# A change to a kernel

A Trainium2 kernel in raw Bass. Each change is traced through the code before it is run; then its result is given, and at the end why.

## The inputs

From the reference program:

~~~python
kernel_name = 'mk_gnn_resnorm_d2_gnn_r32_75f28a'
~~~

The reference program's inputs, by name, type and shape:

~~~text
x: float32 [3125, 128]
src: int32 [100000]
dst: int32 [100000]
edge_type_16: int32 [100000]
edge_weight: float32 [100000]
L0_gnn_W: float32 [128, 128]
L0_gnn_b: float32 [128]
L0_gnn_gamma: float32 [128]
L0_gnn_beta: float32 [128]
L1_gnn_W_rel: float32 [3, 16, 128, 128]
L1_gnn_b_rel: float32 [3, 128]
L1_gnn_W_loop: float32 [3, 128, 128]
L1_gnn_W_gat: float32 [3, 128, 128]
L1_gnn_attn_l: float32 [3, 4, 32]
L1_gnn_attn_r: float32 [3, 4, 32]
L1_gnn_b_gat: float32 [3, 128]
L1_gnn_W_fuse: float32 [256, 128]
L1_gnn_b_fuse: float32 [128]
L1_gnn_W_gate: float32 [129, 128]
L1_gnn_b_gate: float32 [128]
~~~

## The kernel

This version passes the check below. Parts that the changes do not touch are left out, as marked.

~~~python
import numpy as np
import concourse.bass as bass
from concourse import mybir
from contextlib import ExitStack
F32 = mybir.dt.float32
I32 = mybir.dt.int32
BF16 = mybir.dt.bfloat16
F16 = mybir.dt.float16
ALU = mybir.AluOpType
ACT = mybir.ActivationFunctionType
AX = mybir.AxisListType.X
D = 128
N = 3125
E = 100000
R = 16
H = 4
DH = D // H
L = 3
P = 125
TILES = E // P
KT = 4
PASSES = TILES // KT
NP = 5
TS = NP * KT
RING = (0, 1, 2, 0, 1)
SUPERS = PASSES // NP
W = 20
RC = R * W
HC = H * W
CH = 500
CHUNKS = -(-N // CH)
NPAD = CHUNKS * CH
CT = CH // P
CH2 = CT * D
PARTS = 3
SPLIT = D + H
ROW = SPLIT + PARTS * D // 2
SLOTS = TS // CT
LOOPED = (CHUNKS - 1) // 2 * 2
ER_EARLY = 2
LOOPED_ROWS = SLOTS // 2 * 2
SR = 100
SC = E // SR
SK = SC // P
HK = SK // 2
NR = -(-N // W)
FAR = 1.0e30
NONE = -1.0e28
WIDE = 60.0
WEIGHT_LOADS = 13 + 2 * L
EMPTY = 1.0e-37
OUT_PARTS = ((0, 8), (8, 16), (16, N // P))
EPS = 1e-5
SLOPE = 0.2
def spread(ap, dim, n):
    ap = ap.unsqueeze(dim)
    shape = list(ap.shape)
    shape[dim] = n
    return ap.broadcast_to(shape)
def chunks(engine, looped):
    with engine.Fori(0, looped // 2) as two:
        for b in range(2):
            yield engine.snap(two * 2 + b), CT, b
    for c in range(looped, CHUNKS):
        yield c, min(CT, N // P - c * CT), c % 2
def build(nc, x, src, dst, etype, eweight, w0, b0, gamma, beta, wrel, brel, wloop, wgat,
          attnl, attnr, bgat, wfuse, bfuse, wgate, bgate, out, tables, x1_dram, most_dram):
    ctx = ExitStack()
    with ctx:
        def sb(name, shape, dt=F32):
            return ctx.enter_context(nc.sbuf_tensor(name, shape, dt))
        def psum(name, shape):
            return ctx.enter_context(nc.psum_tensor(name, shape, F32))
        def sem(name):
            return ctx.enter_context(nc.semaphore(name))
        ident = sb("ident", [128, 128])
        ones = sb("ones", [128, 128])
        mean_w = sb("mean_w", [128, 128])
        iota = sb("iota", [128, 160])
        pidx_i = sb("pidx_i", [128, 1], I32)
        pidx = sb("pidx", [128, 1])
        eps = sb("eps", [128, 1])
        wrel_sb = sb("wrel_sb", [128, R, D])
        wloop_sb = sb("wloop_sb", [128, L, D])
        wgat_sb = sb("wgat_sb", [128, L, D])
        wfuse_sb = sb("wfuse_sb", [128, 2, D])
        wgate_sb = sb("wgate_sb", [128, D])
        w0t = sb("w0t", [128, D])
        cols = sb("cols", [128, 8 + 2 * L])
        GAMMA, BETA, BFUSE, BGATE, WTW, GB, TW = range(7)
        BREL, BGAT = 8, 8 + L
        centre = sb("centre", [128, 2, D])
        row_w = sb("row_w", [128, SPLIT])
        wl = sb("wl", [128, L, H])
        wr = sb("wr", [128, L, H])
        wr_b = sb("wr_b", [128, H, P])
        dst_t = sb("dst_t", [P, TILES])
        ety_t = sb("ety_t", [P, TILES])
        src_t = sb("src_t", [P, TILES + TS], I32)
        gmin0 = sb("gmin0", [P, PASSES])
        gbase = sb("gbase", [P, PASSES])
        base_i = sb("base_i", [P, SUPERS, 8], I32)
        rounds_f = sb("rounds_f", [P, 2])
        rounds_i = sb("rounds_i", [P, 1], I32)
        er_b = sb("er_b", [128, H, NPAD])
        acc = sb("acc", [128, 3, NPAD])
        h_t = sb("h_t", [128, NPAD])
        el_all = sb("el_all", [P, CHUNKS * CT, H])
        gmx = sb("gmx", [P, H])
        idx = sb("idx", [P, 2, TS], I32)
        rows = sb("rows", [P, TS, ROW])
        var = sb("var", [P, 3, CHUNKS * CT])
        rows_b = rows[:, :, :].bitcast(BF16)
        rel = sb("rel", [P, 3, KT, RC], BF16)
        wts = sb("wts", [P, 3, KT, HC])
        agg_flat = sb("agg_flat", [128, 5 * CH])
        agg = agg_flat[:, 0:NP * (RC + HC)].rearrange("p (a c) -> p a c", a=NP)
        part = sb("part", [128, 3, NP * W])
        ld = sb("ld", [P, TILES])
        iota16 = sb("iota16", [P, RC], F16)
        far = sb("far", [P, TS, W])
        relkey = sb("relkey", [P, TILES])
# ... lines 123 to 132 left out
        el_wide = small[:, 110:111].bitcast(I32)
        head_of, win_of = small[0:HC, 40:40 + H], small[0:HC, 50:50 + W]
        most_col, most_rhs = small[0:HC, 100:101], small[0:HC, 75:75 + W]
        most_el = acc[0:H, 0, :]
        iota_i = agg_flat[:, 0:RC].bitcast(I32)
        stage = [agg_flat[:, i * CH:(i + 1) * CH] for i in range(5)]
        staged = [sb("staged", [128, CH]), stage[0]]
        er_flat = er_b[:, :, :].rearrange("p a b -> p (a b)")
# ... lines 141 to 149 left out
        bank = [banks[:, i, :] for i in range(8)]
        pair = [banks[0:P, k:k + 2, :].rearrange("p b (t c) -> p (b t) c", c=512 // 2) for k in (4, 6)]
        s = {}
        def S(name):
            if name not in s:
                s[name] = sem(name)
            return s[name]
# ... lines 157 to 159 left out
        WRITES = (-(-CHUNKS // 2), CHUNKS // 2)
# ... lines 161 to 237 left out
        def _(pool):
            nc.gpsimd.iota(iota_i, [[1, RC]], base=0, channel_multiplier=0).then_inc(S("iotas"), 1)
            nc.gpsimd.iota(pidx_i[:, :], [[0, 1]], base=0, channel_multiplier=1).then_inc(S("iotas"), 1)
            nc.gpsimd.memset(ones[:, :], 1.0).then_inc(S("ones_set"), 1)
            nc.gpsimd.memset(mean_w[:, :], 1.0 / D).then_inc(S("ones_set"), 1)
            nc.gpsimd.memset(eps[:, :], EPS).then_inc(S("passes_done"), NP)
# ... lines 244 to 252 left out
            def restart(done):
                pool.nop(nofuse=True)
                pool.dma_reset(gather_sems)
                pool.sem_clear(gather_sems)
                pool.sem_inc(S(done), 1)
            for stage_no in range(L + 1):
# ... lines 259 to 307 left out
                def stage_features(c, tiles, b, n, source, ready, count):
                    pool.wait_ge(S(ready), count)
                    pool.wait_ge(S("rows_major"), n + 1)
                    pool.nop(nofuse=True)
                    nc.gpsimd.tensor_copy(staged[b][:, 0:tiles * P], source[:, bass.ds(c * CH, tiles * P)]
                                          ).then_inc(S("staged"), 1)
# ... lines 314 to 322 left out
                if stage_no < L:
                    nc.gpsimd.memset(acc[:, 0:2, :], 0.0)
                    nc.gpsimd.memset(acc[:, 2, :], EMPTY).then_inc(S("sums_cleared"), 1)
                    pool.wait_ge(S("rows_major"), k0 + CHUNKS + 2)
                    nc.gpsimd.memset(agg_flat[:, :], 0.0).then_inc(S("zeros_set"), 1)
        @block.tensor
        def _(pe):
            def mm(o, a, b, start=True, stop=True):
                return nc.tensor.matmul(o, a, b, start=start, stop=stop)
            pe.wait_ge(S("ident_set"), 1)
# ... lines 333 to 344 left out
            for k in range(4):
                t = mm(bank[2][0:P, k * SR:(k + 1) * SR], ones[0:SR, 0:P],
                       seq_f[2][:, k * SR:(k + 1) * SR])
            t.then_inc(S("spans_spread"), 1)
# ... lines 349 to 352 left out
            t.then_inc(S("loops_transposed"), 1)
            mm(bank[6][:, 0:L], wfuse_sb[:, 0, :], cols[:, BREL:BREL + L], True, False)
            mm(bank[6][:, 0:L], wfuse_sb[:, 1, :], cols[:, BGAT:BGAT + L], False, True).then_inc(S("biases_fused"), 1)
            pe.wait_ge(S("w0_scaled"), 1)
            mm(bank[3][:, D:2 * D], centre[:, 0, :], w0t[:, :]).then_inc(S("w0_folded"), 1)
            mm(bank[7][0:P, 0:D], stage[3][:, D:D + P], stage[4][:, 0:D]).then_inc(S("beta_row"), 1)
            pe.wait_ge(S("loops_kept"), 1)
            for l in range(L):
                m = mm(bank[0][:, l * D:(l + 1) * D], stage[2][:, l * D:(l + 1) * D], wfuse_sb[:, 0, :])
            m.then_inc(S("loops_fused"), 1)
            pe.wait_ge(S("weight_rows"), 1)
            mm(bank[4][:, 0:1], ones[0:SR, :], small[0:SR, 8:9]).then_inc(S("weight_total"), 1)
            pe.wait_ge(S("rounds_set"), 1)
            wide = pe.alloc_register("wide")
            rounds = pe.value_load(rounds_i[0:1, 0:1], min_val=1, max_val=NR)
            def rows_product(n, tiles, b, width, w):
                pe.wait_ge(S("staged"), n + 1)
                pe.wait_ge(S("pair_kept"), n + 1)
                for k in range(tiles):
                    t = mm(pair[b][:, k, 0:width], staged[b][:, k * P:(k + 1) * P], w)
                t.then_inc(S("rows_major"), 1)
            def spread_er(c, tiles, l):
                width = tiles * P + (W if tiles < CT else 0)
                for h in range(H):
                    pe.wait_ge(S("er_kept"), (c + l * CHUNKS) * H + (h + 1))
                    mm(bank[6 + h % 2][0:P, 0:width], wr_b[:, h, :], h_t[:, bass.ds(c * CH, width)]
                       ).then_inc(S("er_major"), 1)
            def project(stage_no, qa):
                pe.wait_ge(S("agg_kept"), qa * NP + 2 * stage_no)
                pe.wait_ge(S("part_ready"), qa + stage_no)
                for r in range(R):
                    mm(bank[4][:, 0:NP * W], wrel_sb[:, r, :], agg[:, :, r * W:(r + 1) * W],
                       r == 0, r == R - 1)
                for h in range(H):
                    m = mm(bank[5][h * DH:(h + 1) * DH, 0:NP * W],
                           wgat_sb[:, stage_no - 1, h * DH:(h + 1) * DH],
                           agg[:, :, RC + h * W:RC + (h + 1) * W])
                m.then_inc(S("projected"), 1)
            for stage_no in range(L + 1):
                if stage_no:
                    pe.wait_ge(wrel_loaded, 16 * stage_no)
                    l = stage_no - 1
                    pe.wait_ge(S("pair_kept"), (stage_no + 1) * CHUNKS + 2)
                    pe.nop(nofuse=True)
                    with pe.Fori(0, ER_EARLY) as c:
                        spread_er(c, CT, l)
                    pe.wait_ge(S("el_max"), stage_no)
                    nc.tensor.transpose(bank[5][0:2 * H, 0:P], small[0:P, 0:2 * H], ident[0:P, 0:P]
                                        ).then_inc(S("el_max_t"), 1)
                    pe.wait_ge(S("el_diag"), stage_no)
                    mm(bank[2][0:P, 0:2 * H], ones[0:2 * H, 0:P], small[0:2 * H, 20:20 + 2 * H]
                       ).then_inc(S("el_max_b"), 1)
                    l = stage_no - 1
                    with pe.Fori(ER_EARLY, CHUNKS - 1) as c:
                        spread_er(c, CT, l)
                    spread_er(CHUNKS - 1, N // P - (CHUNKS - 1) * CT, l)
                    pe.wait_ge(S("el_wide_set"), stage_no)
                    pe.nop(nofuse=True)
                    pe.load(wide, el_wide[0:1, :])
                    with pe.If_eq(wide, 1):
                        pe.wait_ge(S("er_kept"), CHUNKS * H * stage_no + 2)
                        with pe.Fori(0, rounds) as j:
                            with pe.Fori(0, PASSES) as g:
                                pe.wait_ge(S(f"most_cols{l}"), j * PASSES + (g + 2))
                                nc.tensor.transpose(bank[7][0:HC, 0:P], mwin_f[:, 0, :], ident[0:P, 0:P]
                                                    ).then_inc(S(f"most_turned{l}"), 1)
                                pe.wait_ge(S(f"most_spread{l}"), j * PASSES + (g + 1))
                                mm(bank[2][0:H, 0:W], head_of, most_rhs).then_inc(S(f"most_heads{l}"), 1)
                        pe.wait_ge(S(f"most_kept{l}"), rounds * PASSES)
                        pe.wait_ge(S(f"most_restarted{l}"), rounds + 1)
                        pe.nop(nofuse=True)
                    pe.wait_ge(S("zeros_set"), stage_no)
                    for k in (RING[3], RING[4], 3):
                        m = mm(bank[k][:, 0:RC + HC], ones[:, :], agg_flat[:, 0:RC + HC])
                    m.then_inc(S("banks_zeroed"), 1)
                with pe.Fori(0, rounds) as j:
                    pe.wait_ge(S("restarted"), j + (1 if stage_no == 0 else rounds * stage_no + 1))
                    pe.nop(nofuse=True)
                    with pe.Fori(0, SUPERS) as sp_no:
                        q = pe.snap((rounds * stage_no + j) * SUPERS + sp_no)
                        if stage_no == 0:
                            pe.wait_ge(S("hits_set"), q + 1)
                            pe.wait_ge(S("sum_kept"), q + 1)
                            for i in range(NP):
                                pe.wait_ge(gathered[i], (sp_no + 1) * (16 * KT))
                                for t in range(KT):
                                    m = mm(bank[0][:, i * W:(i + 1) * W], rows[:, i * KT + t, 0:D],
                                           far[:, i * KT + t, :], t == 0, t == KT - 1)
                                m.then_inc(S("passes_done"), 1)
                        else:
                            qa = pe.snap((rounds * (stage_no - 1) + j) * SUPERS + sp_no)
                            for i in range(NP):
                                pe.wait_ge(gathered[i], (sp_no + 1) * (16 * KT))
                                pe.wait_ge(S("onehots"), qa * NP + (i + 1))
                                pe.wait_ge(S("agg_kept"), qa * NP + (2 * (stage_no - 1) + (1, 2, 2, 3, 4)[i]))
                                for t in range(KT):
                                    for k in range(PARTS):
                                        c0 = 2 * SPLIT + k * D
                                        mm(bank[RING[i]][:, 0:RC], rows_b[:, i * KT + t, c0:c0 + D],
                                           rel[:, RING[i], t, :], t == 0 and k == 0, t == KT - 1 and k == PARTS - 1)
                                pe.wait_ge(S("weights_set"), qa * NP + (i + 2))
                                for t in range(KT):
                                    mm(bank[RING[i]][:, RC:RC + HC], rows[:, i * KT + t, 0:D],
                                       wts[:, RING[i], t, :], t == 0, t == KT - 1)
                                if i == 0:
                                    pe.wait_ge(S("den_kept"), qa + stage_no)
                                for t in range(KT):
                                    m = mm(bank[3][:, i * HC:(i + 1) * HC], ones[0:P, :],
                                           wts[:, RING[i], t, :], t == 0, t == KT - 1)
                                m.then_inc(S("passes_done"), 1)
                                if i == 0:
                                    project(stage_no, qa)
                if stage_no:
                    project(stage_no, pe.snap(rounds * (SUPERS * stage_no)))
                if stage_no == 0:
                    for c, tiles, b in chunks(pe, LOOPED):
                        rows_product(c, tiles, b, 2 * D, centre[:, :, :].rearrange("p a d -> p (a d)"))
                    for c in range(CHUNKS):
                        last = min((c + 1) * CT, N // P)
                        pe.wait_ge(S("x1_rows"), 1 + [last <= b for _, b in OUT_PARTS].index(True))
                        if c >= 2:
                            pe.wait_ge(S("h_set"), c - 1)
                        for k in range(c * CT, last):
                            t = nc.tensor.transpose(bank[c % 2][:, (k - c * CT) * P:(k - c * CT + 1) * P],
                                                    normed_rows[:, k, :], ident[0:P, 0:P])
                        t.then_inc(S("x1_turned"), 1)
                else:
                    l = stage_no - 1
                    pe.wait_ge(S("sums_ready"), stage_no + 1)
                    pe.nop(nofuse=True)
                    for c, tiles, b in chunks(pe, LOOPED):
                        n = c + l * CHUNKS
                        width = tiles * P
                        cc = bass.ds(c * CH, width)
                        pe.wait_ge(S("h_set"), n + CHUNKS)
                        mm(bank[1][:, 0:width], wfuse_sb[:, 0, :], acc[:, 0, cc], True, False)
                        mm(bank[1][:, 0:width], wloop_sb[:, l, :], h_t[:, cc], False, False)
                        pe.wait_ge(S("branches"), n + 1)
                        mm(bank[1][:, 0:width], wfuse_sb[:, 1, :], acc[:, 1, cc], False, True).then_inc(S("fused"), 1)
                    if l == 0:
                        for c, tiles, b in chunks(pe, LOOPED):
                            width = tiles * P
                            pe.wait_ge(S("gate_in"), c + 1)
                            pe.wait_ge(S("gate_set"), c + 1)
                            mm(bank[2][:, 0:width], wgate_sb[:, :], acc[:, 0, bass.ds(c * CH, width)]
                               ).then_inc(S("gated"), 1)
                for c, tiles, b in chunks(pe, LOOPED):
# ... lines 500 to 505 left out
        def _(dve):
            v = nc.vector
            def linker(name, base=0):
                n = [0]
                def link(ins):
                    n[0] += 1
                    ins.then_inc(S(name), 1)
                    dve.wait_ge(S(name), base + n[0])
                return link
# ... lines 515 to 534 left out
            for a in range(3):
                for half in range(2):
                    dve.wait_ge(S("edges_transposed"), 2 * a + half + 1)
                    o = dsts[a][:, 0:TILES].rearrange("p (t k) -> p k t", k=SK)[:, half * HK:(half + 1) * HK, :]
                    i_ = bank[half][0:P, 0:HK * SR].rearrange("p (k t) -> p k t", t=SR)
                    ins = v.tensor_scalar(o, i_, scale[a], None, ALU.mult)
                    ins.then_inc(S("edges_tiled"), 1)
            dve.wait_ge(S("edges_tiled"), 6)
            for k, c in enumerate((0, 1, 4, 5)):
# ... lines 544 to 546 left out
            for k in range(4):
                o = (gmin0[:, :], gspan)[k // 2].rearrange("p (t a) -> p a t", a=2)[:, k % 2, :]
                ins = v.tensor_copy(o, bank[2][0:P, k * SR:(k + 1) * SR])
            link(ins)
            link(v.tensor_reduce(rounds_f[:, 0:1], gspan, AX, ALU.max))
            link(v.tensor_scalar(base_f[:, 0:NR], iota[0:P, 0:NR], float(W), None, ALU.mult))
# ... lines 553 to 583 left out
            for i, o in enumerate((wl, wr)):
                link(v.tensor_tensor(attn_b[i], attn_b[i], wgat_sb[:, :, :].rearrange("p l d -> p (l d)"), ALU.mult))
                ins = v.tensor_reduce(o[:, :, :].rearrange("p l h -> p (l h)"),
                                      attn_b[i].rearrange("p (g j) -> p g j", j=DH), AX, ALU.add)
                link(ins)
            wide = dve.alloc_register("wide")
            rounds = dve.value_load(rounds_i[0:1, 0:1], min_val=1, max_val=NR)
# ... lines 591 to 593 left out
            def add_part(n3, addr, name, base, done):
                lk = linker(name, base)
                for i in range(NP):
                    a = acc[:, 0:n3, bass.ds(addr[i], W)]
                    ins = v.tensor_tensor(a, a, part[:, 0:n3, i * W:(i + 1) * W], ALU.add)
                    if i < NP - 1:
                        lk(ins)
                ins.then_inc(S(done), 1)
            cur = [dve.alloc_register(f"base{i}") for i in range(NP)]
            prev = [dve.alloc_register(f"prev{i}") for i in range(NP)]
            def values(regs):
                return [dve.snap(r_, min_val=0, max_val=N) for r_ in regs]
# ... lines 606 to 622 left out
            def end_round(name, j, keyed):
                nk = 7 if keyed else 3
                v.tensor_scalar(gbase[:, :], gbase[:, :], float(W), None, ALU.add).then_inc(S(name), 1)
                dve.wait_ge(S(name), j * (nk + 1) + (nk + 1))
                dve.nop(nofuse=True)
            def find_most(l):
                lk = linker(f"most_start{l}")
                lk(v.tensor_reduce(head_of, ident[0:HC, 0:HC].rearrange("p (h w) -> p h w", w=W), AX, ALU.add))
                lk(v.tensor_reduce(win_of, ident[0:HC, 0:HC].rearrange("p (h w) -> p w h", w=W), AX, ALU.add))
                v.memset(mwin_f[0:1, 0, 0:1], 0.0).then_inc(S(f"most_cols{l}"), 1)
                lk(v.memset(most_el, -FAR))
                lk(v.tensor_copy(gbase[:, :], gmin0[:, :]))
                with dve.Fori(0, rounds) as j:
                    start_round(f"most_round{l}", j, False)
                    with dve.Fori(0, SUPERS) as sp_no:
# ... lines 638 to 646 left out
                        for i in range(NP):
# ... lines 648 to 653 left out
                            dve.wait_ge(S(f"most_turned{l}"), n + 1)
                            lk(v.tensor_reduce(most_col, bank[7][0:HC, 0:P], AX, ALU.max))
                            v.tensor_scalar(most_rhs, win_of, most_col, None, ALU.mult
                                            ).then_inc(S(f"most_spread{l}"), 1)
# ... lines 658 to 669 left out
            def sweep(stage_no, exact):
# ... lines 671 to 673 left out
                with dve.Fori(0, rounds) as j:
# ... lines 675 to 682 left out
                    with dve.Fori(0, SUPERS) as sp_no:
                        q = dve.snap((rounds * stage_no + j) * SUPERS + sp_no)
                        ql = dve.snap(j * SUPERS + sp_no)
                        dve.load(cur, base_i[0:1, bass.ds(sp_no, 1), 0:NP])
                        bases = values(cur)
                        ld_s = spread(ld[:, bass.ds(sp_no * TS, TS)], 2, W)
                        cols_w = spread(iota[0:P, 0:W], 1, TS)
                        if stage_no == 0:
                            dve.wait_ge(S("passes_done"), (q + 1) * NP)
                            v.tensor_tensor(far[:, :, :], cols_w, ld_s, ALU.is_equal
                                            ).then_inc(S("hits_set"), 1)
                            dve.wait_ge(S("sum_ready"), q + 1)
                            add_part(1, bases, "added0", ql * (NP - 1), "sum_kept")
                        else:
                            qa = dve.snap((rounds * l + j) * SUPERS + sp_no)
                            lk = linker("far_steps", qa * 2)
                            lk(v.tensor_tensor(far[:, :, :], cols_w, ld_s, ALU.not_equal))
                            lk(v.tensor_scalar(far[:, :, :], far[:, :, :], -FAR, None, ALU.mult))
                            for i in range(NP):
                                g0 = i * KT
                                lk = linker("score_steps", (qa * NP + i) * 3)
                                er_w = er_b[0:P, :, bass.ds(bases[i], W)]
                                dve.wait_ge(gathered[i], (sp_no + 1) * (16 * KT))
                                v.tensor_tensor(raw, spread(far[:, g0:g0 + KT, :], 2, H),
                                                spread(rows[:, g0:g0 + KT, D:D + H], 3, W), ALU.add)
                                most = mwin[:, 0, :, :] if exact else spread(gmx[:, :], 2, W)
                                if exact:
                                    dve.wait_ge(S(f"window_loaded{l}"), ((ql * NP) + (i + 1)) * 16)
                                lk(v.tensor_tensor(mwin[:, 0, :, :], er_w, most, ALU.add))
                                v.tensor_tensor(raw, raw, spread(er_w, 1, KT), ALU.add)
                                lk(v.scalar_tensor_tensor(out=mwin[:, 1, :, :], in0=mwin[:, 0, :, :], scalar=SLOPE,
                                                          in1=mwin[:, 0, :, :], op0=ALU.mult, op1=ALU.max))
                                if exact:
                                    v.memset(small[0:1, 131:132], 0.0).then_inc(S(f"window_used{l}"), 1)
                                dve.wait_ge(S("weights_set"), qa * NP + (i + 1))
                                lk(v.scalar_tensor_tensor(out=score_f, in0=raw_f, scalar=SLOPE, in1=raw_f,
                                                          op0=ALU.mult, op1=ALU.max))
                                v.tensor_tensor(score_f, score_f,
                                                spread(mwin[:, 1, :, :].rearrange("p h w -> p (h w)"), 1, KT),
                                                ALU.subtract).then_inc(S("scores_set"), 1)
                                dve.wait_ge(S("passes_done"), q * NP + (4, 5, 5, 6, 7)[i])
                                for t in range(KT):
                                    ins = v.tensor_scalar(rel[:, RING[i], t, :], iota16[:, :],
                                                          relkey[:, bass.ds(sp_no * TS + (g0 + t), 1)], None,
                                                          ALU.is_equal)
                                ins.then_inc(S("onehots"), 1)
                                if i == 2:
                                    addr = values(prev)
                                    dve.wait_ge(S("part_ready"), qa + (stage_no + 1))
                                    add_part(3, addr, "added", qa * (NP - 1), "part_kept")
                            for a, b in zip(prev, bases):
                                dve.reg_mov(a, b)
                    end_round("rounds_layer" if stage_no else "rounds_first", jl, stage_no > 0)
            for stage_no in range(L + 1):
                l = stage_no - 1
                if stage_no:
                    lk = linker("largest_el", (stage_no - 1) * 5)
                    dve.wait_ge(S("el_kept"), CHUNKS * stage_no)
                    els = el_all[:, 0:N // P, :].rearrange("p n h -> p h n")
                    v.tensor_reduce(small[0:P, 0:H], els, AX, ALU.max)
                    lk(v.tensor_reduce(small[0:P, 8:8 + H], els, AX, ALU.min))
                    v.tensor_scalar(small[0:P, H:2 * H], small[0:P, 8:8 + H], -1.0, None, ALU.mult
                                    ).then_inc(S("el_max"), 1)
                    dve.wait_ge(S("el_max_t"), stage_no)
                    lk(v.tensor_reduce(small[0:2 * H, 16:17], bank[5][0:2 * H, 0:P], AX, ALU.max))
                    v.tensor_scalar(small[0:2 * H, 20:20 + 2 * H], ident[0:2 * H, 0:2 * H], small[0:2 * H, 16:17],
                                    None, ALU.mult).then_inc(S("el_diag"), 1)
                    dve.wait_ge(S("el_max_b"), stage_no)
                    lk(v.tensor_copy(gmx[:, :], bank[2][0:P, 0:H]))
                    lk(v.tensor_tensor(small[0:P, 30:30 + H], gmx[:, :], bank[2][0:P, H:2 * H], ALU.add))
                    lk(v.tensor_reduce(small[0:P, 35:36], small[0:P, 30:30 + H], AX, ALU.max))
                    v.tensor_scalar(el_wide[0:P, :], small[0:P, 35:36], WIDE, None, ALU.is_gt
                                    ).then_inc(S("el_wide_set"), 1)
                    dve.wait_ge(S("sums_cleared"), stage_no)
                    dve.wait_ge(S("el_wide_set"), stage_no)
                    dve.nop(nofuse=True)
                    for r_ in prev:
                        dve.reg_mov(r_, 0)
                    dve.load(wide, el_wide[0:1, :])
                    with dve.If_eq(wide, 1):
                        find_most(l)
                if stage_no:
                    with dve.If_eq(wide, 1):
                        sweep(stage_no, True)
                    with dve.Else():
                        sweep(stage_no, False)
                else:
                    sweep(0, False)
                if stage_no:
                    qe = dve.snap(rounds * (SUPERS * stage_no))
                    addr = values(prev)
                    dve.wait_ge(S("part_ready"), qe + (stage_no + 1))
                    add_part(3, addr, "added_last", l * (NP - 1), "part_kept")
                lr = min(stage_no, L - 1)
                v.tensor_copy(row_w[:, D:SPLIT], wl[:, lr, :])
                v.tensor_copy(wr_b[:, :, :], spread(wr[:, lr, :], 2, P)).then_inc(S("sums_ready"), 1)
                def squares_sum(c, tiles, n):
                    dve.wait_ge(S("squared"), n + 1)
                    v.tensor_reduce(var[:, 0, bass.ds(c * CT, tiles)],
                                    squares[:, bass.ds(c * CH2, tiles * D)].rearrange("p (k d) -> p k d", d=D),
                                    AX, ALU.add).then_inc(S("var_set"), 1)
                def deviation(n):
                    v.tensor_scalar(var[:, 1, 0:N // P], var[:, 0, 0:N // P], 1.0 / D, None, ALU.mult).then_inc(S("var_mean"), 1)
                    dve.wait_ge(S("deviation"), n + 1)
                    v.reciprocal(var[:, 2, 0:N // P], var[:, 2, 0:N // P]).then_inc(S("var_inverse"), 1)
                    dve.wait_ge(S("var_inverse"), n + 1)
                per_node = lambda k, a=0, b=N // P: spread(var[:, k, a:b], 2, D)
                if stage_no == 0:
                    for c, tiles, b in chunks(dve, LOOPED):
                        squares_sum(c, tiles, c)
                    dve.wait_ge(S("var_set"), CHUNKS)
                    deviation(0)
                    dve.wait_ge(S("pair_kept"), CHUNKS + 2)
                    lk = linker("residual_steps")
                    lk(v.tensor_tensor(normed_rows, normed_rows, per_node(2), ALU.mult))
                    lk(v.tensor_tensor(normed_rows, normed_rows, x_rows, ALU.add))
                    lk(v.tensor_reduce(var[:, 0, 0:N // P], normed_rows, AX, ALU.add))
                    lk(v.tensor_scalar(var[:, 1, 0:N // P], var[:, 0, 0:N // P], 1.0 / D, None, ALU.mult))
                    v.tensor_tensor(normed_rows, normed_rows, per_node(1), ALU.subtract).then_inc(S("x1_centred"), 1)
                    dve.wait_ge(S("x1_squared"), 1)
                    lk(v.tensor_reduce(var[:, 0, 0:N // P], squares_rows, AX, ALU.add))
                    deviation(1)
                    for a, b in OUT_PARTS:
                        v.tensor_tensor(normed_rows[:, a:b, :], normed_rows[:, a:b, :], per_node(2, a, b), ALU.mult
                                        ).then_inc(S("x1_rows"), 1)
                else:
                    fb = l * CHUNKS
                    for c, tiles, b in chunks(dve, LOOPED):
                        cc = bass.ds(c * CH, tiles * P)
                        v.reciprocal(acc[:, 2, cc], acc[:, 2, cc]).then_inc(S("den_inverse"), 1)
                        dve.wait_ge(S("den_inverse"), c + (fb + 1))
                        v.tensor_tensor(acc[:, 1, cc], acc[:, 1, cc], acc[:, 2, cc], ALU.mult
                                        ).then_inc(S("branches"), 1)
                    if stage_no in (1, L):
                        if stage_no == L:
                            dve.wait_ge(S("x1_back"), 16)
                        for c, tiles, b in chunks(dve, LOOPED):
                            cc = bass.ds(c * CH, tiles * P)
                            dve.wait_ge(S("h_set"), c + (stage_no * CHUNKS + 1))
                            if stage_no == 1:
                                dve.wait_ge(S("gate_set"), c + 2)
                            if stage_no == 1:
                                ins = v.tensor_tensor(h_t[:, cc], h_t[:, cc], acc[:, 2, cc], ALU.mult)
                            else:
                                ins = v.tensor_tensor(h_t[:, cc], h_t[:, cc], er_b[:, 0, cc], ALU.add)
                            ins.then_inc(S("h_changed"), 1)
                if stage_no < L:
                    k0 = stage_no * CHUNKS
                    for c, tiles, b in chunks(dve, LOOPED_ROWS):
                        slot = bass.ds((c % SLOTS if isinstance(c, int) else c) * CT, tiles)
                        full = rows[:, slot, 0:D]
                        piece = [rows_b[:, slot, 2 * SPLIT + k * D:2 * SPLIT + (k + 1) * D] for k in range(PARTS)]
                        left = rest[:, 0:tiles, :]
                        lk = linker("piece_steps", (c + k0) * 2)
                        dve.wait_ge(S("pair_kept"), c + (k0 + CHUNKS + 3))
                        lk(v.tensor_tensor(left, full, piece[0], ALU.subtract))
                        v.tensor_copy(el_all[:, bass.ds(c * CT, tiles), :], rows[:, slot, D:SPLIT]
                                      ).then_inc(S("el_kept"), 1)
                        lk(v.tensor_copy(piece[1], left))
                        v.tensor_tensor(piece[2], left, piece[1], ALU.subtract).then_inc(S("table_rows"), 1)
                        dve.wait_ge(S("table_rows"), c + (k0 + 1))
                else:
                    for c, tiles, b in chunks(dve, LOOPED):
                        squares_sum(c, tiles, c + CHUNKS)
                    dve.wait_ge(S("var_set"), 2 * CHUNKS)
                    deviation(2)
                    for a, b in OUT_PARTS:
                        v.tensor_tensor(normed_rows[:, a:b, :], normed_rows[:, a:b, :], per_node(2, a, b), ALU.mult
                                        ).then_inc(S("out_rows"), 1)
        @block.scalar
        def _(act):
            a_ = nc.scalar
            act.wait_ge(S("rounds_set"), 1)
            rounds = act.value_load(rounds_i[0:1, 0:1], min_val=1, max_val=NR)
            act.wait_ge(S("passes_done"), NP)
            act.wait_ge(S("folded"), 1)
            def centred_kept(c, tiles, b, part_no):
                a_.activation(squares[:, bass.ds(c * CH2, tiles * D)].rearrange("p (k d) -> p k d", d=D),
                              pair[b][:, 0:tiles, 0:D], ACT.Square).then_inc(S("squared"), 1)
                a_.activation(normed[:, bass.ds(c * CH2, tiles * D)].rearrange("p (k d) -> p k d", d=D),
                              pair[b][:, 0:tiles, part_no * D:(part_no + 1) * D], ACT.Copy).then_inc(S("pair_kept"), 1)
            def deviation(n):
                act.wait_ge(S("var_mean"), n + 1)
                a_.activation(var[:, 2, 0:N // P], var[:, 1, 0:N // P], ACT.Sqrt, bias=eps[0:P, 0:1]).then_inc(S("deviation"), 1)
            def keep_agg(i, q):
                act.wait_ge(S("passes_done"), q * NP + (i + (NP + 1)))
                a_.activation(agg[:, i, :], bank[RING[i]][:, 0:RC + HC], ACT.Copy).then_inc(S("agg_kept"), 1)
            def keep_den(qa, stage_no):
                act.wait_ge(S("part_kept"), qa + stage_no)
                for h in range(H):
                    den = bank[3][h * DH:(h + 1) * DH, 0:NP * HC].rearrange("p (i g w) -> p i g w", g=H, w=W)
                    ins = a_.activation(part[h * DH:(h + 1) * DH, 2, :].rearrange("p (i w) -> p i w", w=W),
                                        den[:, :, h, :], ACT.Copy)
                ins.then_inc(S("den_kept"), 1)
            def keep_part(qa, stage_no):
                act.wait_ge(S("projected"), qa + stage_no)
                a_.activation(part[:, 0, :], bank[4][:, 0:NP * W], ACT.Copy)
                a_.activation(part[:, 1, :], bank[5][:, 0:NP * W], ACT.Copy).then_inc(S("part_ready"), 1)
            for stage_no in range(L + 1):
                if stage_no:
                    a_.activation(small[:, 150:151], eps[:, 0:1], ACT.Exp)
                    for c, tiles, b in chunks(act, LOOPED):
                        width = tiles * P + (W if tiles < CT else 0)
                        for h in range(H):
                            act.wait_ge(S("er_major"), (c + (stage_no - 1) * CHUNKS) * H + (h + 1))
                            a_.activation(er_b[0:P, h, bass.ds(c * CH, width)], bank[6 + h % 2][0:P, 0:width], ACT.Copy
                                          ).then_inc(S("er_kept"), 1)
                    act.wait_ge(S("banks_zeroed"), stage_no)
                with act.Fori(0, rounds) as j:
                    with act.Fori(0, SUPERS) as sp_no:
                        q = act.snap((rounds * stage_no + j) * SUPERS + sp_no)
                        if stage_no == 0:
                            act.wait_ge(S("passes_done"), (q + 2) * NP)
                            a_.activation(part[:, 0, :], bank[0][:, 0:NP * W], ACT.Copy).then_inc(S("sum_ready"), 1)
                        else:
                            qa = act.snap((rounds * (stage_no - 1) + j) * SUPERS + sp_no)
                            def exponent(i):
                                act.wait_ge(S("scores_set"), qa * NP + (i + 1))
                                a_.activation(wts[:, RING[i], :, :], score_f, ACT.Exp
                                              ).then_inc(S("weights_set"), 1)
                            keep_agg(3, q - 1)
                            exponent(0)
                            keep_agg(4, q - 1)
                            keep_den(qa, stage_no)
                            exponent(1)
                            keep_part(qa, stage_no)
                            keep_agg(0, q)
                            exponent(2)
                            keep_agg(1, q)
                            exponent(3)
                            keep_agg(2, q)
                            exponent(4)
                if stage_no:
                    qe = act.snap(rounds * (SUPERS * stage_no))
                    q = act.snap(rounds * (SUPERS * (stage_no + 1)))
                    keep_agg(3, q - 1)
                    keep_agg(4, q - 1)
                    keep_den(qe, stage_no)
                    keep_part(qe, stage_no)
                if stage_no == 0:
                    for c, tiles, b in chunks(act, LOOPED):
                        act.wait_ge(S("rows_major"), c + 3)
                        centred_kept(c, tiles, b, 1)
                    deviation(0)
                    act.wait_ge(S("x1_centred"), 1)
                    a_.activation(squares_rows, normed_rows, ACT.Square).then_inc(S("x1_squared"), 1)
                    deviation(1)
                    for c in range(CHUNKS):
                        act.wait_ge(S("x1_turned"), c + 1)
                        n = min(CH, N - c * CH)
                        a_.activation(h_t[:, c * CH:c * CH + n], bank[c % 2][:, 0:n], ACT.Copy
                                      ).then_inc(S("h_set"), 1)
                else:
                    l = stage_no - 1
                    if l == 0:
                        act.wait_ge(S("x1_saved"), 16)
                    for c, tiles, b in chunks(act, LOOPED):
                        width = tiles * P
                        cc = bass.ds(c * CH, width)
                        act.wait_ge(S("fused"), c + (l * CHUNKS + 1))
                        if l == 0:
                            a_.activation(acc[:, 0, cc], bank[1][:, 0:width], ACT.Identity,
                                          bias=cols[:, BREL + l:BREL + l + 1]).then_inc(S("gate_in"), 1)
                        a_.activation(h_t[:, cc], bank[1][:, 0:width], ACT.Relu,
                                      bias=cols[:, BREL + l:BREL + l + 1]).then_inc(S("h_set"), 1)
                    if l == 0:
                        for c, tiles, b in chunks(act, LOOPED):
                            width = tiles * P
                            act.wait_ge(S("gated"), c + 1)
                            a_.activation(acc[:, 2, bass.ds(c * CH, width)], bank[2][:, 0:width], ACT.Sigmoid,
                                          bias=cols[:, GB:GB + 1]).then_inc(S("gate_set"), 1)
                k0 = (stage_no + 1) * CHUNKS
                for c, tiles, b in chunks(act, LOOPED_ROWS):
                    if stage_no < L and isinstance(c, int) and c >= SLOTS:
                        act.wait_ge(table_written[(c - SLOTS) % 2], 16 * (stage_no * WRITES[(c - SLOTS) % 2] + 1))
                    act.wait_ge(S("rows_major"), c + (k0 + 3))
                    if stage_no < L:
                        slot = bass.ds((c % SLOTS if isinstance(c, int) else c) * CT, tiles)
                        a_.activation(rows_b[:, slot, 2 * SPLIT:2 * SPLIT + D], pair[b][:, 0:tiles, 0:D], ACT.Copy)
# ... lines 962 to 967 left out
NAMES = ["x", "src", "dst", "edge_type_16", "edge_weight", "L0_gnn_W", "L0_gnn_b", "L0_gnn_gamma", "L0_gnn_beta",
         "L1_gnn_W_rel", "L1_gnn_b_rel", "L1_gnn_W_loop", "L1_gnn_W_gat", "L1_gnn_attn_l", "L1_gnn_attn_r",
         "L1_gnn_b_gat", "L1_gnn_W_fuse", "L1_gnn_b_fuse", "L1_gnn_W_gate", "L1_gnn_b_gate"]
def kernel(**inputs):
# ... lines 972 to 975 left out
    for name in NAMES:
        a = np.ascontiguousarray(inputs[name])
        arrays[f"in_{name}"] = a
        args.append(nc.dram_tensor(f"in_{name}", a.shape, mybir.dt.from_np(a.dtype), kind="ExternalInput").ap())
    out = nc.dram_tensor("out_x", (N, D), F32, kind="ExternalOutput").ap()
    tables = [nc.dram_tensor(f"table{l}", (N, ROW), F32, kind="Internal").ap() for l in range(L)]
    x1_dram = nc.dram_tensor("x1_t", (D, NPAD), F32, kind="Internal").ap()
    most_dram = nc.dram_tensor("most_el", (H, NPAD), F32, kind="Internal").ap()
# ... lines 984 to 986 left out
~~~

## The check

Each version is built for the chip and then run in the instruction-level simulator with its race detector on. The run must end, and the outputs must be finite and agree with the reference within bounds. A version can fail by a data race, a semaphore race, a deadlock, NaN or inf, wrong values, a read of memory that it has not written, or a refusal by the build. The simulator fills memory that was never written with NaN and refuses most reads of bytes that still belong to an earlier tile.

## Change 1, to the kernel above

~~~diff
--- before.py
+++ after.py
@@ -37,7 +37,7 @@
 ROW = SPLIT + PARTS * D // 2
 SLOTS = TS // CT
 LOOPED = (CHUNKS - 1) // 2 * 2
-ER_EARLY = 2
+ER_EARLY = 3
 LOOPED_ROWS = SLOTS // 2 * 2
 SR = 100
 SC = E // SR
@@ -422,9 +422,7 @@
                         pe.wait_ge(S(f"most_restarted{l}"), rounds + 1)
                         pe.nop(nofuse=True)
                     pe.wait_ge(S("zeros_set"), stage_no)
-                    for k in (RING[3], RING[4], 3):
-                        m = mm(bank[k][:, 0:RC + HC], ones[:, :], agg_flat[:, 0:RC + HC])
-                    m.then_inc(S("banks_zeroed"), 1)
+                    pe.wait_ge(S("banks_zeroed"), stage_no)
                 with pe.Fori(0, rounds) as j:
                     pe.wait_ge(S("restarted"), j + (1 if stage_no == 0 else rounds * stage_no + 1))
                     pe.nop(nofuse=True)
@@ -753,6 +751,9 @@
                     lk(v.tensor_reduce(small[0:P, 35:36], small[0:P, 30:30 + H], AX, ALU.max))
                     v.tensor_scalar(el_wide[0:P, :], small[0:P, 35:36], WIDE, None, ALU.is_gt
                                     ).then_inc(S("el_wide_set"), 1)
+                    for k in (RING[3], RING[4], 3):
+                        ins = v.memset(bank[k][:, 0:RC + HC], 0.0)
+                    ins.then_inc(S("banks_zeroed"), 1)
                     dve.wait_ge(S("sums_cleared"), stage_no)
                     dve.wait_ge(S("el_wide_set"), stage_no)
                     dve.nop(nofuse=True)
@@ -888,6 +889,7 @@
                             a_.activation(er_b[0:P, h, bass.ds(c * CH, width)], bank[6 + h % 2][0:P, 0:width], ACT.Copy
                                           ).then_inc(S("er_kept"), 1)
                     act.wait_ge(S("banks_zeroed"), stage_no)
+                    act.wait_ge(S("zeros_set"), stage_no)
                 with act.Fori(0, rounds) as j:
                     with act.Fori(0, SUPERS) as sp_no:
                         q = act.snap((rounds * stage_no + j) * SUPERS + sp_no)
~~~

### Trace

1. Hunks in order.
 - `ER_EARLY` goes from 2 to 3. This moves chunk 2 of `spread_er` (banks 6 and 7, `er_major`, `er_kept`) ahead of the `el_max` wait.
 - TensorE: three zero matmuls into banks 0, 1 and 3 go, with their read of `agg_flat` and their `banks_zeroed` increment. A wait on `banks_zeroed` replaces them.
 - VectorE: three memsets of `bank[k][:, 0:400]`, k = 0, 1, 3, with the increment on the last.
 - ScalarE: an added wait on `zeros_set`.

2. Constants: CHUNKS = 7, CT = 4, H = 4, RC+HC = 320+80 = 400 fp32 = 1600 bytes, inside a 2 KiB bank. The Trainium skill lets VectorE write PSUM with 4-byte dtypes, and these banks are F32. The operand is legal.

3. Who last used banks 0, 1 and 3 before the memsets?
 - Before stage 1, bank 0 held the `x1_turned` transposes, read by ScalarE for `h_set`.
 - In later stages bank 1 held the `fused` sums, read by ScalarE into `h_t`. Bank 3 held the denominators, read in `keep_den`.
 - All those ScalarE reads precede its table-row activations, which raise `pair_kept`.
 - TensorE waits `pair_kept >= (stage_no + 1) * CHUNKS + 2`. That is 16 at stage 1: two initial increments plus 7 plus 7, the last chunk of stage 0.
 - Only then does it issue the matmul that raises `el_max_b`, and VectorE waits for that before the memsets. MATMULs complete in program order, and ScalarE is strict FIFO. Old readers and writers are therefore finished, at stages 1, 2 and 3 alike.

4. Can another engine touch these banks during the memsets? After `el_max_b`, TensorE runs `spread_er` for c = 3..5 and 6 into banks 6 and 7, while ScalarE reads 6 and 7. The wide branch uses banks 7 and 2. Next, TensorE stops at `pe.wait_ge(S("banks_zeroed"), stage_no)` and ScalarE at its wait of the same name. No one shares banks 0, 1 or 3 meanwhile.

5. Does one increment cover three memsets? VectorE is strict FIFO and the increment fires on completion of the third, after the earlier two. VectorE is now the sole printed incrementer, one step per stage: 1, 2, 3.

6. First consumers at stage 1, qa = 0:
 - `keep_agg(3, q-1)` reads bank 0, `keep_agg(4, q-1)` bank 1, and `keep_den` bank 3 columns 0:400. All see zeros.
 - TensorE's i = 0 matmul into bank 0 needs `agg_kept` at 1, so it follows the first read. Bank 1 needs 2. Bank 3 needs `den_kept`.
 - Every following group starts with `start=True`, so the memset's lack of effect on written bits leaves no stale accumulation.

7. The removed matmuls also chained `agg_flat`: the GpSimd memset, `zeros_set`, the matmul read, `banks_zeroed`, then ScalarE's write of `agg[:, 3, :]`. Without the matmul, could ScalarE write before the GpSimd clear lands? The added `act.wait_ge(S("zeros_set"), stage_no)` stands before the sweep's first `keep_agg`. `project` reads slots 0..2 as zeros, and TensorE keeps its own `zeros_set` wait. That chain closes.

8. Could the new waits cycle?
 - The memsets need `el_max_b`, which needs `el_diag` and the early `spread_er` chunks. Those need ScalarE's `er_kept`, all before ScalarE's `banks_zeroed` wait.
 - `zeros_set` needs `rows_major` from the preceding stage, already issued. No cycle appears.

9. `ER_EARLY = 3`, by hand at stage 1: c = 2, h = 3 waits `er_kept >= 12`. With two initial increments, that is ScalarE's tenth copy, for c = 2, h = 1, whose source `er_major` is already due. The late loop becomes c = 3, 4, 5, then 6, so no chunk repeats. Chunk 2 reads `h_t[:, 1000:1500]`, untouched after `pair_kept`.

10. Chunk 2 of `er_b` may now be written before VectorE's `el_max`, while its table rows may be in progress with `rest`. If `rest` lay on columns 1000:1500 of some head in `er_flat`, that would race. The definitions of `rest`, `squares` and `normed` are left out. The printed code already writes chunks 0 and 1 at that time, and no printed line places a live buffer in chunk 2. The previous stage's `er_w` reads ended before `sums_ready`, and the stage-0 row views were consumed before `x1_turned`. This stays open only in the unseen aliases.

11. Weighing: the banks are idle through `el_max_b`, consumers are held by `banks_zeroed`, and `agg_flat` is held by the added wait. The riskiest new access is the VectorE write to banks 0, 1 and 3, closed by `dve.wait_ge(S("el_max_b"), stage_no)`. The forecast is a pass, with the unseen aliasing of `er_b` against chunk 2 as the residual risk of a data race.

Verdict before the run: it passes the check (chance of passing: 82 in 100).

### Result

The version passed the check.

## Why change 1 passed

A near version failed with a data race:

~~~text
RaceCondition: Single-core race (core 0)
WRITE(agg_flat) without proper synchronization with prior op WRITE(agg_flat) which is Pool instruction #870, but this WRITE is only synchronized with Pool instructions through #867.
Prior Instruction I-747 :  PL Memset wait:S[rows_major]>=16 out=[dt.float32@agg_flat_set:[[2500, 128], [1, 2500]]] mode=Const constant=0  update:S[zeros_set]++1
Current Instruction I-8426 : ACT Activation wait:S[passes_done]>=R[Activation_tmp_8423] out=[dt.float32@agg_flat_set+1200:[[2500, 128], [1, 400]]] in=[dt.float32@banks_set:[[4096, 128], [1, 400]], 0, 1, 0] func=ActivationFunctionType.Copy  update:S[agg_kept]++1
~~~

From that version to this one:

~~~diff
--- before.py
+++ after.py
@@ -890,4 +890,5 @@
                                           ).then_inc(S("er_kept"), 1)
                     act.wait_ge(S("banks_zeroed"), stage_no)
+                    act.wait_ge(S("zeros_set"), stage_no)
                 with act.Fori(0, rounds) as j:
                     with act.Fori(0, SUPERS) as sp_no:
~~~

The place most likely to break was `agg_flat`. GpSimd clears it with `nc.gpsimd.memset(agg_flat[:, :], 0.0).then_inc(S("zeros_set"), 1)`, and ScalarE's first `keep_agg(3, q - 1)` writes slot 3, at element 3 × 400 = 1200.

In the passing kernel TensorE waited for `zeros_set`, ran three zero matmuls that read `agg_flat`, and raised `banks_zeroed`. ScalarE's wait on `banks_zeroed` therefore also ordered it after the clear. The change lets VectorE raise `banks_zeroed` after its memsets, and VectorE has not waited for `zeros_set`. Its `sums_cleared` wait covers only Pool work issued before the `agg_flat` memset.

The added `act.wait_ge(S("zeros_set"), stage_no)` restores the order. The near version lacks only that line. Its message names exactly this pair: the Pool memset I-747, instruction #870, and the Activation I-8426 writing `agg_flat_set+1200`, synchronized with Pool only through #867.

The deciding rule, from the code and the message, is that a semaphore carries only what its incrementer has completed or waited for, directly or through other engines' waits.

For the PSUM banks, `dve.wait_ge(S("el_max_b"), stage_no)` puts the memsets after the old users, and `banks_zeroed` holds the next ones.

The trace in hindsight. The forecast was right. Step 7 decided it: it saw that the removed matmuls had carried the `agg_flat` order to ScalarE and closed the gap with the added `zeros_set` wait, which is the near version's fault. The counts hold: `pair_kept` 2 + 7 + 7 = 16, and `er_kept` 12 is the tenth copy after two initial increments.

Step 3 rests in part on left-out lines, since the table-row increment of `pair_kept` is not printed; the initial increments in steps 3 and 9 are not printed either. Step 10 left open whether `rest`, `squares` or `normed` overlaps chunk 2 of `er_b`; the pass does not settle that, it shows only that this checker's run found no race there. Behaviour on the chip is not run.

To carry over. When a semaphore's increment moves to another engine, list every buffer whose order the old incrementer carried through its own waits and reads, and check that each waiter still gets that order by a printed wait.
